# A change to a kernel

A Trainium2 kernel in raw Bass. Each change is traced through the code before it is run; then its result is given, and at the end why.

## The inputs

From the reference program:

~~~python
kernel_name = 'mk_dlrm_tower_d1_rec_r8_613f3c'
~~~

The reference program's inputs, by name, type and shape:

~~~text
dense_ctx: float32 [2048, 16]
ids: int32 [2048, 32]
tbl_0: float32 [12500, 16]
tbl_1: float32 [125000, 16]
tbl_2: float32 [1250, 16]
tbl_3: float32 [1250, 16]
tbl_4: float32 [1000, 16]
tbl_5: float32 [1250, 16]
tbl_6: float32 [1250, 16]
tbl_7: float32 [1000, 16]
tbl_8: float32 [12500, 16]
tbl_9: float32 [1250, 16]
tbl_10: float32 [1250, 16]
tbl_11: float32 [1000, 16]
tbl_12: float32 [12500, 16]
tbl_13: float32 [1000, 16]
tbl_14: float32 [1250, 16]
tbl_15: float32 [12500, 16]
tbl_16: float32 [12500, 16]
tbl_17: float32 [125000, 16]
tbl_18: float32 [1000, 16]
tbl_19: float32 [12500, 16]
tbl_20: float32 [1000, 16]
tbl_21: float32 [1250, 16]
tbl_22: float32 [1000, 16]
tbl_23: float32 [125000, 16]
tbl_24: float32 [12500, 16]
tbl_25: float32 [12500, 16]
tbl_26: float32 [1000, 16]
tbl_27: float32 [1000, 16]
tbl_28: float32 [1250, 16]
tbl_29: float32 [1000, 16]
tbl_30: float32 [125000, 16]
tbl_31: float32 [1000, 16]
W_top1: float32 [208, 512]
b_top1: float32 [512]
W_top2: float32 [512, 256]
b_top2: float32 [256]
W_top3: float32 [256, 1]
L0_rec_W0: float32 [32, 32, 64]
L0_rec_W1: float32 [32, 64, 64]
L0_rec_W2: float32 [32, 64, 64]
~~~

## The kernel

This version passes the check below. Lines that stand in the diff are not repeated here, as marked.

~~~python
import concourse.bass as bass
from concourse import mybir
from contextlib import ExitStack
BATCH, FIELDS, DIM, HID = 2048, 32, 16, 64
P = 128
BLOCK = P
BLOCKS = BATCH // BLOCK
BANK = 512
GROUP_D = BANK // BLOCK
GROUPS = DIM // GROUP_D
STEP = 2 * BANK
STEPS_PER_BLOCK = GROUPS // 2
COLS = DIM * BLOCK
FIELD_GROUP = P // DIM
FIELD_GROUPS = FIELDS // FIELD_GROUP
SCRATCH_DMAS = 2
DUP = 2 * FIELDS
DELTAS = [(1, 2), (2, 4), (9, 2), (0, 4), (16, 4)]
SYMMETRIC = 3
T0 = len(DELTAS)
T1 = FIELDS // 2
LOAD = 4
LOADS = T1 // LOAD
assert LOAD == 4
POOL_EVERY = 4
# ... lines 26 to 37 stand in the diff
    F32, I32 = mybir.dt.float32, mybir.dt.int32
    ALU, ACT, AX = mybir.AluOpType, mybir.ActivationFunctionType, mybir.AxisListType
    scratch = nc.dram_tensor("x0_rows", (BLOCKS, DUP, COLS), F32, kind="Internal")
    def x0_rows(block, row, column, pattern):
        return bass.AP(scratch, block * (DUP * COLS) + (row * COLS + column), pattern)
    ctx = ExitStack()
    with ctx:
        def sb(name, shape, dt=F32):
            return ctx.enter_context(nc.sbuf_tensor(name, shape, dt))
        def pb(name, shape, dt=F32):
            return ctx.enter_context(nc.psum_tensor(name, shape, dt))
        def sem(name):
            return ctx.enter_context(nc.semaphore(name))
        ident = sb("ident", [P, P])
        fold = sb("fold", [P, HID])
        w0 = sb("w0", [P, T0, HID])
        w0_mirror = sb("w0_mirror", [P, SYMMETRIC, HID])
        wk = [sb("w1_sb", [P, T1, HID]), sb("w2_sb", [P, T1, HID])]
        wt1 = sb("wt1", [P, 2, TOP1])
        wt2 = sb("wt2", [P, TOP1 // P, TOP2])
        wt3 = sb("wt3", [P, TOP2 // P, 1])
# ... lines 59 to 105 stand in the diff
        y_done, y_ready = sem("y_done"), sem("y_ready")
        LAST = BLOCKS - 1
# ... lines 108 to 141 stand in the diff
                sp.dma_start(dst, src).then_inc(w_in, 16)
# ... lines 143 to 196 stand in the diff
            pool.wait_ge(ident_ready, 1)
            nc.gpsimd.affine_select(out=ident[:, :], in_=ident[:, :], compare_op=ALU.not_equal, fill=1.0, base=0,
                                    pattern=[[-1, P]], channel_multiplier=1).then_inc(ident_ready, 1)
            pool.wait_ge(idx_first_in, 16)
            for f in range(FIELDS):
                gather(f, idx_first[:, f:f + 1], first_gathered)
            for n, base in enumerate((0, -HID)):
# ... lines 204 to 261 stand in the diff
            nc.vector.tensor_tensor(out=w0[:, 0:SYMMETRIC, :], in0=w0[:, 0:SYMMETRIC, :], in1=w0_mirror[:, :, :],
                                    op=ALU.add).then_inc(w0_ready, 1)
            def layer0(step, parity):
                dve.wait_ge(quad_in, 16 * (step + 1))
                for t in range(T0):
                    dve.wait_ge(rot_in[t], 16 * (step + 1))
                    if not (isinstance(step, int) and step * T0 + t < RING_0):
# ... lines 269 to 319 stand in the diff
                if n < 2:
                    for operand, ready in ((xp[n], xp_ready[n]), (xs[n], xs_ready[n])):
                        for ab in range(2):
                            for dst in (0, HID):
                                ins = nc.scalar.activation(operand[dst:dst + HID, ab * BANK:(ab + 1) * BANK],
                                                           acc[bank][HID * ab:HID * ab + HID, :], ACT.Relu)
                        ins.then_inc(ready, 1)
# ... lines 327 to 393 stand in the diff
                                           z[:, ab * BANK:(ab + 1) * BANK], start=first, stop=last)
                ins.then_inc(used, 1)
            def layer0(step, parity, bank):
# ... lines 397 to 404 stand in the diff
                        contract(bank, wk[number - 1][:, j, :], zp[:, k_p, :], j == 0, j == T1 - 1, zp_used)
                        k_p += 1
                    else:
# ... lines 408 to 473 stand in the diff
    from concourse.bass_utils import run_bass_kernel_spmd
    def plain(name):
        return np.ascontiguousarray(inputs[name])
    W0 = plain("L0_rec_W0")
    m = np.arange(FIELDS)[:, None, None]
    delta = np.array([[first + by * i for first, by in DELTAS] for i in range(4)])[None, :, :]
    other = (m + delta) % FIELDS
    arrays = {"dense_t": np.ascontiguousarray(plain("dense_ctx").T), "ids": plain("ids")}
    for f in range(FIELDS):
        arrays[f"tbl_{f}"] = plain(f"tbl_{f}")
    arrays["w0a"] = np.ascontiguousarray(W0[m, other].reshape(P, T0, HID))
    arrays["w0b"] = np.ascontiguousarray(W0[other, m][:, :, :SYMMETRIC].reshape(P, SYMMETRIC, HID))
    for n in (1, 2):
        w = plain(f"L0_rec_W{n}").reshape(T1, P, HID)
        arrays[f"w{n}"] = np.ascontiguousarray(w.transpose(1, 0, 2))
    arrays["w_top1"] = plain("W_top1")
    arrays["b_top1"] = np.ascontiguousarray(plain("b_top1").reshape(TOP1 // P, P).T)
    arrays["w_top2"] = plain("W_top2")
    arrays["b_top2"] = np.ascontiguousarray(plain("b_top2").reshape(TOP2 // P, P).T)
    arrays["w_top3"] = plain("W_top3")
    nc = bacc.Bacc("TRN2", target_bir_lowering=False, num_devices=1)
    aps = {name: nc.dram_tensor(name, a.shape, mybir.dt.from_np(a.dtype), kind="ExternalInput").ap()
           for name, a in arrays.items()}
    out = nc.dram_tensor("out", (1, BATCH), mybir.dt.float32, kind="ExternalOutput").ap()
    build(nc, aps["dense_t"], aps["ids"], [aps[f"tbl_{f}"] for f in range(FIELDS)], aps["w0a"], aps["w0b"],
          aps["w1"], aps["w2"], aps["w_top1"], aps["b_top1"], aps["w_top2"], aps["b_top2"], aps["w_top3"], out)
    r = run_bass_kernel_spmd(nc, [arrays], core_ids=[0])
    return r.results[0]["out"].reshape(BATCH, 1)
~~~

## The check

Each version is built for the chip and then run in the instruction-level simulator with its race detector on. The run must end, and the outputs must be finite and agree with the reference within bounds. A version can fail by a data race, a semaphore race, a deadlock, NaN or inf, wrong values, a read of memory that it has not written, or a refusal by the build. The simulator fills memory that was never written with NaN and refuses most reads of bytes that still belong to an earlier tile.

## Change 1, to the kernel above

~~~diff
--- before.py
+++ after.py
@@ -26,12 +26,13 @@
 POOL_TILES = [j for j in range(T1) if j % POOL_EVERY == POOL_EVERY - 1]
 DVE_TILES = [j for j in range(T1) if j % POOL_EVERY != POOL_EVERY - 1]
 NV, NP = len(DVE_TILES), len(POOL_TILES)
-RING_V, RING_0, RING_P = 6, 2, NP
-EARLY = 20
-LATE = FIELDS - EARLY
+assert LOAD == POOL_EVERY
+RING_V, RING_0, RING_P = 3, 2, NP
+TWICE = T1 // 2
+PART = FIELDS // 2
 TOP1, TOP2 = 512, 256
 Z_COLS = 3 * HID
-CHUNK = BANK
+REST = Z_COLS - P
 def odd_tiles(j):
     return (j + 1) // 2
 def build(nc, dense_t, ids, tables, w0a, w0b, w1, w2, w_top1, b_top1, w_top2, b_top2, w_top3, out):
@@ -59,47 +60,47 @@
         bt1 = sb("bt1", [P, TOP1 // P])
         bt2 = sb("bt2", [P, TOP2 // P])
         idx_first = sb("idx_first", [P, FIELDS], I32)
-        idx_early = sb("idx_early", [P, EARLY], I32)
-        idx_late = sb("idx_late", [P, LATE], I32)
+        idx = [sb("idx_a", [P, PART], I32), sb("idx_b", [P, PART], I32)]
         emb = sb("emb", [P, FIELDS, DIM])
         x0t = sb("x0t", [P, FIELD_GROUPS, BLOCK])
         x0_quad = sb("x0_quad", [P, STEP])
         x0_rot = sb("x0_rot", [P, T0, STEP])
-        spread = sb("spread", [P, T1, STEP])
+        spread_twice = [sb("spread_even", [P, TWICE, STEP]), sb("spread_odd", [P, TWICE, STEP])]
+        spread_once = sb("spread_once", [P, T1 - TWICE, STEP])
+        def spread(j, parity):
+            return (spread_twice[parity], j) if j < TWICE else (spread_once, j - TWICE)
         xs = [sb("x1_sb", [P, STEP]), sb("x2_sb", [P, STEP])]
         z0 = sb("z0", [P, RING_0, STEP])
         zv = sb("zv", [P, RING_V, STEP])
         zp = sb("zp", [P, RING_P, STEP])
         act_out = [sb(f"act_out{n}", [P, STEPS_PER_BLOCK * GROUP_D, BLOCK]) for n in range(3)]
-        pooled = sb("pooled", [P, 3, BATCH])
-        top_z = spread[:, 0:1, :].rearrange("p a (t n) -> p (a t) n", t=2)
-        top_h1 = spread[:, 1:3, :].rearrange("p a (t n) -> p (a t) n", t=2)
-        top_h2 = spread[:, 3:4, :].rearrange("p a (t n) -> p (a t) n", t=2)
-        top_y = spread[0:1, 4:6, :].rearrange("p a n -> p (a n)")
-        dense = spread[:, 6:8, :].rearrange("p a n -> p (a n)")
+        pooled = sb("pooled", [P, 3, BLOCK])
+        top_z = sb("top_z", [P, 2, BLOCK])
+        top_h1 = sb("top_h1", [P, TOP1 // P, BLOCK])
+        top_h2 = sb("top_h2", [P, TOP2 // P, BLOCK])
+        top_y = sb("top_y", [1, BLOCK])
         acc = [pb("acc0", [P, BANK]), pb("acc1", [P, BANK])]
         xp = [pb("x1_ps", [P, STEP]), pb("x2_ps", [P, STEP])]
         pt = pb("pt", [P, FIELD_GROUPS, BLOCK])
-        top_ps = pb("top_ps", [P, BANK])
+        top_ps = pb("top_ps", [P, TOP1 // P, BLOCK])
         w_in = sem("w_in")
-        idx_first_in, idx_early_in, idx_late_in = sem("idx_first_in"), sem("idx_early_in"), sem("idx_late_in")
-        first_gathered, early_gathered, late_gathered = sem("first_gathered"), sem("early_gathered"), sem("late_gathered")
+        idx_first_in, idx_in = sem("idx_first_in"), [sem("idx_a_in"), sem("idx_b_in")]
+        first_gathered, gathered = sem("first_gathered"), [sem("gathered_a"), sem("gathered_b")]
         scratch_written = sem("scratch_written")
         quad_in = sem("quad_in")
         rot_in = [sem(f"rot_in{t}") for t in range(T0)]
         full_in = [sem(f"full_in{g}") for g in range(LOADS)]
         half_in = [sem(f"half_in{g}") for g in range(LOADS)]
-        dense_in = sem("dense_in")
-        out_written = sem("out_written")
+        dense_in, out_written = sem("dense_in"), sem("out_written")
         ident_ready, fold_ready, w0_ready = sem("ident_ready"), sem("fold_ready"), sem("w0_ready")
-        transposed, x0t_ready = sem("transposed"), sem("x0t_ready")
+        transposed, x0t_ready = [sem("transposed_a"), sem("transposed_b")], sem("x0t_ready")
         spread_ready = sem("spread_ready")
         z0_ready, zv_ready, zp_ready = sem("z0_ready"), sem("zv_ready"), sem("zp_ready")
         z0_used, zv_used, zp_used = sem("z0_used"), sem("zv_used"), sem("zp_used")
         xp_ready = [sem("x1_ps_ready"), sem("x2_ps_ready")]
         xs_ready = [sem("x1_sb_ready"), sem("x2_sb_ready")]
         evacuated = sem("evacuated")
-        pooled_ready = [sem(f"pooled_ready{n}") for n in range(3)]
+        pooled_ready = sem("pooled_ready")
         fold_done, top_z_ready = sem("fold_done"), sem("top_z_ready")
         h1_done, h1_ready = sem("h1_done"), sem("h1_ready")
         h2_done, h2_ready = sem("h2_done"), sem("h2_ready")
@@ -108,34 +109,36 @@
         block = ctx.enter_context(nc.Block())
         @block.sync
         def _(sp):
-            def load_operands0(b, h, step):
-                sp.wait_ge(z0_ready, step * T0)
+            ids_b = ids.rearrange("(n p) f -> n p f", p=BLOCK)
+            def load_idx(part, b):
+                sp.dma_start(idx[part][:, :], ids_b[b, :, part * PART:(part + 1) * PART]).then_inc(idx_in[part], 16)
+            def load_quad(b, h):
                 sp.dma_start(x0_quad[:, :], x0_rows(b, 0, h * STEP, [[COLS, FIELDS], [0, 4], [1, STEP]])
                              ).then_inc(quad_in, 16)
-                for t, (first, by) in enumerate(DELTAS):
-                    sp.dma_start(x0_rot[:, t, :],
-                                 x0_rows(b, first, h * STEP, [[COLS, FIELDS], [by * COLS, 4], [1, STEP]])
-                                 ).then_inc(rot_in[t], 16)
+            def load_rot(b, h, t):
+                first, by = DELTAS[t]
+                sp.dma_start(x0_rot[:, t, :],
+                             x0_rows(b, first, h * STEP, [[COLS, FIELDS], [by * COLS, 4], [1, STEP]])
+                             ).then_inc(rot_in[t], 16)
             def load_spread(b, h, g):
-                for odd in range(2):
+                tiles, at = spread(LOAD * g, h)
+                for odd in (1, 0):
                     rows = HID // 2 if odd else HID
                     for field in range(2):
-                        j = LOAD * g + odd
-                        sp.dma_start(spread[HID * field:HID * field + rows, j:j + LOAD - 1:2, :],
-                                     x0_rows(b, 2 * j + field, h * STEP,
+                        sp.dma_start(tiles[HID * field:HID * field + rows, at + odd:at + odd + LOAD - 1:2, :],
+                                     x0_rows(b, 2 * (LOAD * g + odd) + field, h * STEP,
                                              [[0, rows], [4 * COLS, LOAD // 2], [1, STEP]])
                                      ).then_inc((half_in if odd else full_in)[g], 16)
             def write_scratch(b):
                 for half in range(2):
                     sp.dma_start(x0_rows(b, half * FIELDS, 0, [[BLOCK, P], [FIELD_GROUP * COLS, FIELD_GROUPS], [1, BLOCK]]),
                                  x0t[:, :, :]).then_inc(scratch_written, 16)
-            ids_b = ids.rearrange("(n p) f -> n p f", p=BLOCK)
             sp.dma_start(idx_first[:, :], ids_b[0, :, :]).then_inc(idx_first_in, 16)
-            sp.dma_start(idx_early[:, :], ids_b[1, :, 0:EARLY]).then_inc(idx_early_in, 16)
-            sp.dma_start(idx_late[:, :], ids_b[1, :, EARLY:FIELDS]).then_inc(idx_late_in, 16)
+            load_idx(0, 1)
+            load_idx(1, 1)
             for dst, src in ((w0[:, :, :], w0a), (w0_mirror[:, :, :], w0b), (wk[0][:, :, :], w1),
                              (wk[1][:, :, :], w2), (wt1[:, 0, :], w_top1[0:P, :]),
-                             (wt1[0:Z_COLS + DIM - P, 1, :], w_top1[P:Z_COLS + DIM, :]),
+                             (wt1[0:REST + DIM, 1, :], w_top1[P:Z_COLS + DIM, :]),
                              (wt2[:, :, :], w_top2.rearrange("(t p) n -> p t n", p=P)),
                              (wt3[:, 0, :], w_top3[0:P, :]), (wt3[:, 1, :], w_top3[P:2 * P, :]),
                              (bt1[:, :], b_top1), (bt2[:, :], b_top2)):
@@ -143,54 +146,75 @@
             sp.wait_ge(x0t_ready, 1)
             write_scratch(0)
             sp.wait_ge(scratch_written, 16 * SCRATCH_DMAS)
-            load_operands0(0, 0, 0)
+            load_quad(0, 0)
+            for t in range(T0):
+                load_rot(0, 0, t)
             for g in range(LOADS):
                 load_spread(0, 0, g)
-            load_operands0(0, 1, 1)
-            def half(i, h, last=False, more=True):
+            sp.wait_ge(gathered[0], 16 * PART)
+            load_idx(0, 2)
+            sp.wait_ge(z0_ready, T0)
+            load_quad(0, 1)
+            for t in range(T0):
+                load_rot(0, 1, t)
+            def half(i, h):
                 s = 2 * i + h
-                nb, nh = (i, 1) if h == 0 else (i + 1, 0)
-                if h == 1 and not last:
-                    load_operands0(i + 1, 1, 2 * i + 3)
-                if not (last and h == 1):
-                    for g in range(LOADS):
-                        sp.wait_ge(zp_used, NP * (2 * s + 1) + (g + 1))
-                        load_spread(nb, nh, g)
-                        if h == 0 and g == 0 and more:
-                            sp.wait_ge(early_gathered, 16 * EARLY * (i + 1))
-                            sp.dma_start(idx_early[:, :], ids_b[i + 2, :, 0:EARLY]).then_inc(idx_early_in, 16)
-                if h == 0 and not last:
-                    sp.wait_ge(x0t_ready, i + 2)
-                    write_scratch(i + 1)
+                next_b, next_h = (i, 1) if h == 0 else (i + 1, 0)
+                more = not (isinstance(i, int) and i >= LAST)
+                if h == 1 and not more:
+                    return
+                for g in range(TWICE // LOAD):
+                    if not (isinstance(s, int) and s == 0):
+                        sp.wait_ge(zp_used, NP * (2 * s - 1) + (g + 1))
+                    load_spread(next_b, next_h, g)
+                if h == 0:
+                    if not (isinstance(i, int) and i == 0):
+                        if not (isinstance(i, int) and i == 1):
+                            sp.wait_ge(h1_done, i - 1)
+                        sp.dma_start(top_z[REST:REST + DIM, 1, :], dense_t[:, bass.ds((i - 1) * BLOCK, BLOCK)]
+                                     ).then_inc(dense_in, 16)
+                    if not (isinstance(i, int) and i >= LAST - 1):
+                        sp.wait_ge(gathered[1], 16 * PART * (i + 1))
+                        load_idx(1, i + 2)
                     if more:
-                        sp.wait_ge(late_gathered, 16 * LATE * (i + 1))
-                        sp.dma_start(idx_late[:, :], ids_b[i + 2, :, EARLY:FIELDS]).then_inc(idx_late_in, 16)
-                    sp.wait_ge(scratch_written, 16 * SCRATCH_DMAS * (i + 2))
-                    load_operands0(i + 1, 0, 2 * i + 2)
-            with sp.Fori(0, LAST - 1) as i:
-                half(i, 0)
-                half(i, 1)
-            half(LAST - 1, 0, more=False)
-            half(LAST - 1, 1, more=False)
-            half(LAST, 0, last=True, more=False)
-            sp.wait_ge(zp_used, NP * 4 * BLOCKS)
-            sp.dma_start(dense[Z_COLS - P:Z_COLS - P + DIM, :], dense_t).then_inc(dense_in, 16)
-            for c in range(BATCH // CHUNK):
-                sp.wait_ge(y_ready, c + 1)
-                sp.dma_start(out[:, c * CHUNK:(c + 1) * CHUNK], top_y[:, c * CHUNK:(c + 1) * CHUNK]
-                             ).then_inc(out_written, 16)
-            sp.wait_ge(out_written, 16 * (BATCH // CHUNK))
+                        sp.wait_ge(x0t_ready, i + 2)
+                        write_scratch(i + 1)
+                        sp.wait_ge(scratch_written, 16 * SCRATCH_DMAS * (i + 2))
+                if more:
+                    sp.wait_ge(z0_ready, T0 * (s + 2))
+                    load_quad(i + 1, h)
+                    for t in range(2):
+                        load_rot(i + 1, h, t)
+                for g in range(TWICE // LOAD, LOADS):
+                    sp.wait_ge(zp_used, NP * (2 * s + 1) + (g + 1))
+                    load_spread(next_b, next_h, g)
+                if more:
+                    for t in range(2, T0):
+                        load_rot(i + 1, h, t)
+                if h == 1 and not (isinstance(i, int) and i >= LAST - 2):
+                    sp.wait_ge(gathered[0], 16 * PART * (i + 2))
+                    load_idx(0, i + 3)
+            half(0, 0)
+            half(0, 1)
+            with sp.Fori(1, LAST - 2) as i:
+                half(i, 0)
+                half(i, 1)
+            for i in range(LAST - 2, LAST + 1):
+                half(i, 0)
+                half(i, 1)
+            sp.wait_ge(h1_done, LAST)
+            sp.dma_start(top_z[REST:REST + DIM, 1, :], dense_t[:, LAST * BLOCK:BATCH]).then_inc(dense_in, 16)
+            sp.wait_ge(out_written, 16 * BLOCKS)
         @block.gpsimd
         def _(pool):
-            def gather(f, idx, gathered):
+            def gather(f, idx_ap, done):
                 nc.gpsimd.indirect_dma_start(emb[:, f, :], None, tables[f],
-                                             bass.IndirectOffsetOnAxis(ap=idx, axis=0)).then_inc(gathered, 16)
-            def early(f):
-                gather(f, idx_early[:, f:f + 1], early_gathered)
-            def late(f):
-                gather(EARLY + f, idx_late[:, f:f + 1], late_gathered)
-            def product(layer, run, k):
-                nc.gpsimd.tensor_tensor(out=zp[:, k, :], in0=spread[:, POOL_TILES[k], :], in1=xs[layer - 1][:, :],
+                                             bass.IndirectOffsetOnAxis(ap=idx_ap, axis=0)).then_inc(done, 16)
+            def gather_part(part, n):
+                gather(part * PART + n, idx[part][:, n:n + 1], gathered[part])
+            def product(layer, j, k, parity):
+                tiles, at = spread(j, parity)
+                nc.gpsimd.tensor_tensor(out=zp[:, k, :], in0=tiles[:, at, :], in1=xs[layer - 1][:, :],
                                         op=ALU.mult).then_inc(zp_ready, 1)
             nc.gpsimd.memset(ident[:, :], 0.0).then_inc(ident_ready, 1)
             nc.gpsimd.memset(fold[:, :], 0.0).then_inc(fold_ready, 1)
@@ -204,58 +228,48 @@
                 pool.wait_ge(fold_ready, n + 1)
                 nc.gpsimd.affine_select(out=fold[:, :], in_=fold[:, :], compare_op=ALU.not_equal, fill=1.0, base=base,
                                         pattern=[[-1, HID]], channel_multiplier=1).then_inc(fold_ready, 1)
-            pool.wait_ge(idx_early_in, 16)
-            pool.wait_ge(idx_late_in, 16)
-            pool.wait_ge(transposed, 1)
-            for f in range(EARLY - NP):
-                early(f)
-            pool.wait_ge(xs_ready[0], 1)
-            for k in range(NP):
-                pool.wait_ge(spread_ready, odd_tiles(POOL_TILES[k]))
-                product(1, 0, k)
-                early(EARLY - NP + k)
-            def half(i, h, last=False, more=True):
+            for part in range(2):
+                pool.wait_ge(idx_in[part], 16)
+                pool.wait_ge(transposed[part], 1)
+                for n in range(PART):
+                    gather_part(part, n)
+            pool.wait_ge(transposed[0], 2)
+            pool.wait_ge(idx_in[0], 32)
+            def half(i, h):
                 s = 2 * i + h
-                if h == 0 and not last:
-                    for f in range(LATE - NP):
-                        late(f)
-                if h == 1 and more:
-                    for f in range(NP, EARLY - 2 * NP):
-                        early(f)
-                for k in range(NP):
-                    if h == 0 and not last:
-                        late(LATE - NP + k)
-                    if h == 1 and more:
-                        early(EARLY - 2 * NP + k)
+                last = isinstance(i, int) and i == LAST
+                more = not (isinstance(i, int) and i >= LAST - 1)
+                if more:
+                    for n in range(PART - 2 * NP):
+                        gather_part(h, n)
+                for k, j in enumerate(POOL_TILES):
+                    if more:
+                        gather_part(h, PART - 2 * NP + k)
                     if k == 0:
                         pool.wait_ge(xs_ready[1], s + 1)
                     pool.wait_ge(zp_used, NP * (2 * s) + k + 1)
-                    product(2, 2 * s + 1, k)
+                    product(2, j, k, h)
                 if last and h == 1:
                     return
-                pool.wait_ge(xs_ready[0], s + 2)
-                for k in range(NP):
+                for k, j in enumerate(POOL_TILES):
+                    if k == 0:
+                        pool.wait_ge(xs_ready[0], s + 2)
+                    if k == NP - 1 and more and (h == 0 or not (isinstance(i, int) and i == LAST - 2)):
+                        pool.wait_ge(transposed[1 - h], i + (2 if h == 0 else 3))
+                        pool.wait_ge(idx_in[1 - h], 16 * (i + (2 if h == 0 else 3)))
                     pool.wait_ge(zp_used, NP * (2 * s + 1) + k + 1)
-                    if h == 0 and more and k == 1:
-                        pool.wait_ge(transposed, i + 2)
-                        pool.wait_ge(idx_early_in, 16 * (i + 2))
-                    if h == 1 and more and k == NP - 1:
-                        pool.wait_ge(idx_late_in, 16 * (i + 2))
-                    pool.wait_ge(spread_ready, T1 // 2 * (s + 1) + odd_tiles(POOL_TILES[k]))
-                    product(1, 2 * s + 2, k)
-                    if h == 0 and more and k > 0:
-                        if k == 1:
-                            early(0)
-                        early(k)
-                    if h == 1 and more:
-                        early(EARLY - NP + k)
-            with pool.Fori(0, LAST - 1) as i:
-                half(i, 0)
-                half(i, 1)
-            half(LAST - 1, 0, more=False)
-            half(LAST - 1, 1, more=False)
-            half(LAST, 0, last=True, more=False)
-            half(LAST, 1, last=True, more=False)
+                    pool.wait_ge(spread_ready, T1 // 2 * (s + 1) + odd_tiles(j))
+                    product(1, j, k, 1 - h)
+                    if more:
+                        gather_part(h, PART - NP + k)
+            half(0, 0)
+            half(0, 1)
+            with pool.Fori(1, LAST - 2) as i:
+                half(i, 0)
+                half(i, 1)
+            for i in range(LAST - 2, LAST + 1):
+                half(i, 0)
+                half(i, 1)
         @block.vector
         def _(dve):
             dve.wait_ge(w_in, 16 * 11)
@@ -269,51 +283,62 @@
                         dve.wait_ge(z0_used, step * T0 + (t + 1 - RING_0))
                     nc.vector.tensor_tensor(out=z0[:, (parity * T0 + t) % RING_0, :], in0=x0_quad[:, :],
                                             in1=x0_rot[:, t, :], op=ALU.mult).then_inc(z0_ready, 1)
-            def layer(number, step, run):
+            def layer(number, step, parity, run, all_tiles=False):
                 dve.wait_ge(xp_ready[number - 1], step + 1)
-                for k, j in enumerate(DVE_TILES):
-                    if not (isinstance(run, int) and run * NV + k < RING_V):
-                        dve.wait_ge(zv_used, run * NV + (k + 1 - RING_V))
+                k = 0
+                for j in range(T1) if all_tiles else DVE_TILES:
                     if number == 1 and j % 2:
                         dve.wait_ge(spread_ready, step * (T1 // 2) + odd_tiles(j))
                     elif number == 1:
                         dve.wait_ge(full_in[j // LOAD], 32 * (step + 1))
-                    nc.vector.tensor_tensor(out=zv[:, k % RING_V, :], in0=xp[number - 1][:, :], in1=spread[:, j, :],
-                                            op=ALU.mult).then_inc(zv_ready, 1)
+                    tiles, at = spread(j, parity)
+                    if j in POOL_TILES:
+                        slot, ready = zp[:, POOL_TILES.index(j), :], zp_ready
+                    else:
+                        if not (isinstance(run, int) and run * NV + k < RING_V):
+                            dve.wait_ge(zv_used, run * NV + (k + 1 - RING_V))
+                        slot, ready = zv[:, k % RING_V, :], zv_ready
+                        k += 1
+                    nc.vector.tensor_tensor(out=slot, in0=xp[number - 1][:, :], in1=tiles[:, at, :],
+                                            op=ALU.mult).then_inc(ready, 1)
             def pool_dims(n, i, runs=None):
                 dve.wait_ge(evacuated, runs or 6 * i + (3, 5, 7)[n])
-                nc.vector.tensor_reduce(out=pooled[:, n, bass.ds(i * BLOCK, BLOCK)],
-                                        in_=act_out[n][:, :, :].rearrange("p d b -> p b d"),
-                                        axis=AX.X, op=ALU.add).then_inc(pooled_ready[n], 1)
+                if n == 0 and not (isinstance(i, int) and i == 0):
+                    dve.wait_ge(fold_done, i)
+                nc.vector.tensor_reduce(out=pooled[:, n, :], in_=act_out[n][:, :, :].rearrange("p d b -> p b d"),
+                                        axis=AX.X, op=ALU.add).then_inc(pooled_ready, 1)
             layer0(0, 0)
-            layer(1, 0, 0)
-            def body(i, last=False):
+            layer(1, 0, 0, 0, all_tiles=True)
+            def body(i):
+                last = isinstance(i, int) and i == LAST
                 layer0(2 * i + 1, 1)
-                layer(2, 2 * i, 4 * i + 1)
-                layer(1, 2 * i + 1, 4 * i + 2)
+                layer(2, 2 * i, 0, 4 * i + 1)
+                layer(1, 2 * i + 1, 1, 4 * i + 2)
                 pool_dims(0, i)
                 if not last:
                     layer0(2 * i + 2, 0)
-                layer(2, 2 * i + 1, 4 * i + 3)
+                layer(2, 2 * i + 1, 1, 4 * i + 3)
                 pool_dims(1, i)
                 if not last:
-                    layer(1, 2 * i + 2, 4 * i + 4)
+                    layer(1, 2 * i + 2, 0, 4 * i + 4)
                 pool_dims(2, i, 6 * BLOCKS if last else None)
-            with dve.Fori(0, LAST) as i:
+            body(0)
+            with dve.Fori(1, LAST) as i:
                 body(i)
-            body(LAST, last=True)
+            body(LAST)
         @block.scalar
         def _(act):
             def copy_x0t(b):
-                act.wait_ge(transposed, b + 1)
+                act.wait_ge(transposed[1], b + 1)
                 if not (isinstance(b, int) and b == 0):
                     act.wait_ge(scratch_written, 16 * SCRATCH_DMAS * b)
                 nc.scalar.activation(x0t[:, :, :], pt[:, :, :], ACT.Copy).then_inc(x0t_ready, 1)
-            def spread_halves(step, g):
+            def spread_halves(step, parity, g):
                 act.wait_ge(half_in[g], 32 * (step + 1))
                 for j in range(LOAD * g + 1, LOAD * g + LOAD, 2):
+                    tiles, at = spread(j, parity)
                     for q in (0, HID):
-                        ins = nc.scalar.activation(spread[q + 32:q + 64, j, :], spread[q:q + 32, j, :], ACT.Copy)
+                        ins = nc.scalar.activation(tiles[q + 32:q + 64, at, :], tiles[q:q + 32, at, :], ACT.Copy)
                     ins.then_inc(spread_ready, 1)
             def evacuate(n, bank, consumed, count, h):
                 act.wait_ge(consumed, count)
@@ -327,67 +352,71 @@
                 nc.scalar.activation(act_out[n][:, h * GROUP_D:(h + 1) * GROUP_D, :],
                                      acc[bank][:, :].rearrange("p (d b) -> p d b", d=GROUP_D),
                                      ACT.Relu).then_inc(evacuated, 1)
+            def top_z_out(b):
+                act.wait_ge(fold_done, b + 1)
+                nc.scalar.activation(top_z[:, 0, :], top_ps[:, 0, :], ACT.Copy)
+                nc.scalar.activation(top_z[0:REST, 1, :], top_ps[0:REST, 1, :], ACT.Copy).then_inc(top_z_ready, 1)
+            def top_h1_out(b):
+                act.wait_ge(h1_done, b + 1)
+                for t in range(TOP1 // P):
+                    ins = nc.scalar.activation(top_h1[:, t, :], top_ps[:, t, :], ACT.Relu, bias=bt1[:, t:t + 1])
+                ins.then_inc(h1_ready, 1)
+            def top_h2_out(b):
+                act.wait_ge(h2_done, b + 1)
+                for t in range(TOP2 // P):
+                    ins = nc.scalar.activation(top_h2[:, t, :], top_ps[:, t, :], ACT.Relu, bias=bt2[:, t:t + 1])
+                ins.then_inc(h2_ready, 1)
+            def top_y_out(b):
+                act.wait_ge(y_done, b + 1)
+                if not (isinstance(b, int) and b == 0):
+                    act.wait_ge(out_written, 16 * b)
+                nc.scalar.activation(top_y[0:1, :], top_ps[0:1, 0, :], ACT.Copy).then_inc(y_ready, 1)
+                act.wait_ge(y_ready, b + 1)
+                act.dma_start(out[:, bass.ds(b * BLOCK, BLOCK)], top_y[0:1, :]).then_inc(out_written, 16)
             copy_x0t(0)
-            spread_halves(0, 0)
+            spread_halves(0, 0, 0)
             evacuate(0, 0, z0_used, T0, 0)
             for g in range(1, LOADS):
-                spread_halves(0, g)
-            def half(i, h, last=False):
+                spread_halves(0, 0, g)
+            def half(i, h):
                 s = 2 * i + h
+                first, last = isinstance(i, int) and i == 0, isinstance(i, int) and i == LAST
                 end = last and h == 1
                 evacuate(1, (1 + 3 * h) % 2, zp_used, NP * (2 * s + 1), h)
                 if not end:
                     evacuate(0, (2 + 3 * h) % 2, z0_used, T0 * (s + 2), 1 - h)
-                    for g in range(LOADS - 1):
-                        spread_halves(s + 1, g)
                     if h == 0 and not last:
                         copy_x0t(i + 1)
+                    for g in range(TWICE // LOAD):
+                        spread_halves(s + 1, 1 - h, g)
+                if not first:
+                    (top_z_out if h == 0 else top_h2_out)(i - 1)
                 evacuate(2, (3 + 3 * h) % 2, zp_used, NP * (2 * s + 2), h)
                 if not end:
-                    spread_halves(s + 1, LOADS - 1)
-            with act.Fori(0, LAST) as i:
-                half(i, 0)
-                half(i, 1)
-            half(LAST, 0, last=True)
-            half(LAST, 1, last=True)
-            act.wait_ge(zp_used, NP * 4 * BLOCKS)
-            act.wait_ge(dense_in, 16)
-            for c in range(BATCH // CHUNK):
-                cs = slice(c * CHUNK, (c + 1) * CHUNK)
-                rows = Z_COLS - P
-                act.wait_ge(fold_done, c + 1)
-                if c > 0:
-                    act.wait_ge(h1_done, c * (TOP1 // P))
-                nc.scalar.activation(top_z[:, 0, :], acc[0][:, :], ACT.Copy)
-                nc.scalar.activation(top_z[0:rows, 1, :], acc[1][0:rows, :], ACT.Copy)
-                nc.scalar.activation(top_z[rows:rows + DIM, 1, :], dense[rows:rows + DIM, cs], ACT.Copy
-                                     ).then_inc(top_z_ready, 1)
-                for t in range(TOP1 // P):
-                    act.wait_ge(h1_done, c * (TOP1 // P) + t + 1)
-                    if c > 0 and t == 0:
-                        act.wait_ge(h2_done, c * (TOP2 // P))
-                    nc.scalar.activation(top_h1[:, t, :], xp[t // 2][:, (t % 2) * BANK:(t % 2 + 1) * BANK],
-                                         ACT.Relu, bias=bt1[:, t:t + 1]).then_inc(h1_ready, 1)
-                for t in range(TOP2 // P):
-                    act.wait_ge(h2_done, c * (TOP2 // P) + t + 1)
-                    if c > 0 and t == 0:
-                        act.wait_ge(y_done, c)
-                    nc.scalar.activation(top_h2[:, t, :], [top_ps, pt][t][:, :] if t == 0 else
-                                         pt[:, :, :].rearrange("p g b -> p (g b)"),
-                                         ACT.Relu, bias=bt2[:, t:t + 1]).then_inc(h2_ready, 1)
-                act.wait_ge(y_done, c + 1)
-                nc.scalar.activation(top_y[0:1, cs], top_ps[0:1, :], ACT.Copy).then_inc(y_ready, 1)
+                    for g in range(TWICE // LOAD, LOADS):
+                        spread_halves(s + 1, 1 - h, g)
+                if not first:
+                    (top_h1_out if h == 0 else top_y_out)(i - 1)
+            half(0, 0)
+            half(0, 1)
+            with act.Fori(1, LAST) as i:
+                half(i, 0)
+                half(i, 1)
+            half(LAST, 0)
+            half(LAST, 1)
+            for stage in (top_z_out, top_h1_out, top_h2_out, top_y_out):
+                stage(LAST)
         @block.tensor
         def _(pe):
-            def transpose_block(b):
-                by_group = emb[:, :, :].rearrange("p (g m) d -> p g (m d)", g=FIELD_GROUPS)
+            by_group = emb[:, :, :].rearrange("p (g m) d -> p g (m d)", g=FIELD_GROUPS)
+            def transpose_part(part, b):
                 if not (isinstance(b, int) and b == 0):
-                    pe.wait_ge(early_gathered, 16 * EARLY * b)
-                    pe.wait_ge(late_gathered, 16 * LATE * b)
-                    pe.wait_ge(x0t_ready, b)
-                for g in range(FIELD_GROUPS):
+                    pe.wait_ge(gathered[part], 16 * PART * b)
+                    if part == 0:
+                        pe.wait_ge(x0t_ready, b)
+                for g in range(part * FIELD_GROUPS // 2, (part + 1) * FIELD_GROUPS // 2):
                     ins = nc.tensor.transpose(pt[:, g, :], by_group[:, g, :], ident[:, :])
-                ins.then_inc(transposed, 1)
+                ins.then_inc(transposed[part], 1)
             def contract(bank, weights, z, first, last, used):
                 for ab in range(2):
                     ins = nc.tensor.matmul(acc[bank][64 * ab:64 * ab + 64, :], weights,
@@ -397,8 +426,9 @@
                 for t in range(T0):
                     pe.wait_ge(z0_ready, step * T0 + (t + 1))
                     contract(bank, w0[:, t, :], z0[:, (parity * T0 + t) % RING_0, :], t == 0, t == T0 - 1, z0_used)
-            def layer(number, run, bank, between=None):
+            def layer(number, run, bank, between=()):
                 k_v = k_p = 0
+                between = dict(between)
                 for j in range(T1):
                     if j in POOL_TILES:
                         pe.wait_ge(zp_ready, run * NP + (k_p + 1))
@@ -408,66 +438,76 @@
                         pe.wait_ge(zv_ready, run * NV + (k_v + 1))
                         contract(bank, wk[number - 1][:, j, :], zv[:, k_v % RING_V, :], j == 0, j == T1 - 1, zv_used)
                         k_v += 1
-                    if j == 1 and between is not None:
-                        transpose_block(between)
+                    if j in between:
+                        work, b = between[j]
+                        work(b)
+            def top_fold(b):
+                pe.wait_ge(pooled_ready, 3 * (b + 1))
+                if not (isinstance(b, int) and b == 0):
+                    pe.wait_ge(y_ready, b)
+                nc.tensor.matmul(top_ps[0:HID, 0, :], fold[:, :], pooled[:, 0, :], start=True, stop=True)
+                nc.tensor.matmul(top_ps[HID:P, 0, :], fold[:, :], pooled[:, 1, :], start=True, stop=True)
+                nc.tensor.matmul(top_ps[0:HID, 1, :], fold[:, :], pooled[:, 2, :], start=True, stop=True
+                                 ).then_inc(fold_done, 1)
+            def top_h1_mm(b):
+                pe.wait_ge(dense_in, 16 * (b + 1))
+                pe.wait_ge(top_z_ready, b + 1)
+                for t in range(TOP1 // P):
+                    nc.tensor.matmul(top_ps[:, t, :], wt1[:, 0, t * P:(t + 1) * P], top_z[:, 0, :],
+                                     start=True, stop=False)
+                    ins = nc.tensor.matmul(top_ps[:, t, :], wt1[0:REST + DIM, 1, t * P:(t + 1) * P],
+                                           top_z[0:REST + DIM, 1, :], start=False, stop=True)
+                ins.then_inc(h1_done, 1)
+            def top_h2_mm(b):
+                pe.wait_ge(h1_ready, b + 1)
+                for u in range(TOP2 // P):
+                    for t in range(TOP1 // P):
+                        ins = nc.tensor.matmul(top_ps[:, u, :], wt2[:, t, u * P:(u + 1) * P], top_h1[:, t, :],
+                                               start=(t == 0), stop=(t == TOP1 // P - 1))
+                ins.then_inc(h2_done, 1)
+            def top_y_mm(b):
+                pe.wait_ge(h2_ready, b + 1)
+                for u in range(TOP2 // P):
+                    ins = nc.tensor.matmul(top_ps[0:1, 0, :], wt3[:, u, :], top_h2[:, u, :],
+                                           start=(u == 0), stop=(u == TOP2 // P - 1))
+                ins.then_inc(y_done, 1)
             pe.wait_ge(ident_ready, 2)
             pe.wait_ge(first_gathered, 16 * FIELDS)
-            transpose_block(0)
+            transpose_part(0, 0)
+            transpose_part(1, 0)
             pe.wait_ge(w0_ready, 1)
             layer0(0, 0, 0)
             layer(1, 0, 1)
-            def half(i, h, last=False):
+            transpose_part(0, 1)
+            def half(i, h):
                 s = 2 * i + h
+                first, last = isinstance(i, int) and i == 0, isinstance(i, int) and i == LAST
                 end = last and h == 1
                 if not end:
                     pe.wait_ge(evacuated, 3 * s + 1)
                     layer0(s + 1, 1 - h, (2 + 3 * h) % 2)
+                if h == 0 and not last:
+                    transpose_part(1, i + 1)
                 pe.wait_ge(evacuated, 3 * s + 2)
-                layer(2, 2 * s + 1, (3 + 3 * h) % 2)
+                top = [] if first else [(3, ((top_fold, top_h2_mm)[h], i - 1))]
+                layer(2, 2 * s + 1, (3 + 3 * h) % 2, top)
                 if not end:
                     pe.wait_ge(evacuated, 3 * s + 3)
-                    layer(1, 2 * s + 2, (4 + 3 * h) % 2, i + 1 if h == 0 and not last else None)
-            with pe.Fori(0, LAST) as i:
-                half(i, 0)
-                half(i, 1)
-            half(LAST, 0, last=True)
-            half(LAST, 1, last=True)
-            pe.wait_ge(evacuated, 6 * BLOCKS)
-            pe.wait_ge(fold_ready, 3)
-            for n in range(3):
-                pe.wait_ge(pooled_ready[n], BLOCKS)
-            rows = Z_COLS + DIM - P
-            for c in range(BATCH // CHUNK):
-                cs = slice(c * CHUNK, (c + 1) * CHUNK)
-                if c > 0:
-                    pe.wait_ge(top_z_ready, c)
-                nc.tensor.matmul(acc[0][0:HID, :], fold[:, :], pooled[:, 0, cs], start=True, stop=True)
-                nc.tensor.matmul(acc[0][HID:P, :], fold[:, :], pooled[:, 1, cs], start=True, stop=True)
-                nc.tensor.matmul(acc[1][0:HID, :], fold[:, :], pooled[:, 2, cs], start=True, stop=True
-                                 ).then_inc(fold_done, 1)
-                pe.wait_ge(top_z_ready, c + 1)
-                for t in range(TOP1 // P):
-                    if c > 0:
-                        pe.wait_ge(h1_ready, (c - 1) * (TOP1 // P) + t + 1)
-                    dst = xp[t // 2][:, (t % 2) * BANK:(t % 2 + 1) * BANK]
-                    nc.tensor.matmul(dst, wt1[:, 0, t * P:(t + 1) * P], top_z[:, 0, :], start=True, stop=False)
-                    nc.tensor.matmul(dst, wt1[0:rows, 1, t * P:(t + 1) * P], top_z[0:rows, 1, :],
-                                     start=False, stop=True).then_inc(h1_done, 1)
-                if c > 0:
-                    pe.wait_ge(y_ready, c)
-                for u in range(TOP2 // P):
-                    dst = top_ps[:, :] if u == 0 else pt[:, :, :].rearrange("p g b -> p (g b)")
-                    for t in range(TOP1 // P):
-                        if u == 0:
-                            pe.wait_ge(h1_ready, c * (TOP1 // P) + t + 1)
-                        ins = nc.tensor.matmul(dst, wt2[:, t, u * P:(u + 1) * P], top_h1[:, t, :],
-                                               start=(t == 0), stop=(t == TOP1 // P - 1))
-                    ins.then_inc(h2_done, 1)
-                for u in range(TOP2 // P):
-                    pe.wait_ge(h2_ready, c * (TOP2 // P) + u + 1)
-                    ins = nc.tensor.matmul(top_ps[0:1, :], wt3[:, u, :], top_h2[:, u, :],
-                                           start=(u == 0), stop=(u == TOP2 // P - 1))
-                ins.then_inc(y_done, 1)
+                    top = [] if first else [(3, ((top_h1_mm, top_y_mm)[h], i - 1))]
+                    if h == 1 and not (isinstance(i, int) and i >= LAST - 1):
+                        top.append((7, (lambda b: transpose_part(0, b), i + 2)))
+                    layer(1, 2 * s + 2, (4 + 3 * h) % 2, top)
+            half(0, 0)
+            half(0, 1)
+            with pe.Fori(1, LAST - 1) as i:
+                half(i, 0)
+                half(i, 1)
+            for i in (LAST - 1, LAST):
+                half(i, 0)
+                half(i, 1)
+            top_y_mm(LAST - 1)
+            for stage in (top_fold, top_h1_mm, top_h2_mm, top_y_mm):
+                stage(LAST)
 def kernel(**inputs):
     import numpy as np
     import concourse.bacc as bacc
~~~

### Trace

1. Hunks in order.
   - Constants: RING_V 6→3, EARLY/LATE become PART=16, TWICE=8, REST=64.
   - Buffers: `spread` splits into `spread_twice[2]` (tiles 0-7, by step parity) and `spread_once` (tiles 8-15). `pooled` shrinks to one block, the top buffers become their own tensors, and `top_ps` is viewed as 4x128.
   - Semaphores: `idx_in`, `gathered` and `transposed` become pairs, and `pooled_ready` becomes one.
   - SP: new `load_quad`, `load_rot`, changed `load_spread`; the order and waits in `half` change, and the dense load is per block.
   - Pool: gathers in halves, products through `spread(j, parity)`, run 0 products removed.
   - DVE: run 0 does all 16 tiles, with the pool tiles going into `zp`; `pool_dims` waits on `fold_done`.
   - ACT: per-block top stages, and the output DMA is issued from ACT.
   - PE: split transposes, top matmuls inside `layer`, and the final wait on `fold_ready` removed.

2. SBUF bytes per partition.
   - ident 512, fold 256, w0 1280, mirror 768, wk 8192, wt1 4096, wt2 4096, wt3/bt1/bt2 32, idx 256, emb 2048, x0t 2048. Subtotal 23584.
   - quad 4096, rot 20480, spread_twice 65536, spread_once 32768, xs 8192, z0 8192, zv 12288, zp 16384, act_out 12288. Subtotal 180224.
   - pooled 1536, top_z 1024, h1 2048, h2 1024, y 512. Subtotal 6144.
   - The total is 209952 against about 208 KiB, so about 2,900 bytes remain and padding of the few small tensors fits.
   - PSUM: acc 2 + xp 4 + pt 1 + top_ps 1 = 8 banks.

3. Slices of `load_spread`. For g=1, at=4 and odd=1, the slice `5:8:2` gives tiles 5 and 7. The source rows are 2*5+field with step 4 rows, so 10 and 14, matching tiles 5 and 7. For g=3, `spread(12, h)` gives at=4 in `spread_once`, in bounds.

4. Are the destination bytes free when step s+1 is loaded?
   - For g in 0..1, `sp.wait_ge(zp_used, NP * (2 * s - 1) + (g + 1))`. The buffer of parity s+1 was last read in step s-1, whose layer 2 is run 2s-1. PE takes tiles in order, so count 4(2s-1)+g+1 means tile 4g+3 and all before it were consumed.
   - s=1: the wait is for 5, run 1, pool tile 0. At s=0 parity 1 is fresh.
   - For g=2,3 the count 4(2s+1)+g+1 covers step s. The bytes are free in both cases.

5. Does the semaphore for the arrival still identify the load? Both parities share `full_in[g]` and `half_in[g]`, and two DMAs per step give each 32. The DVE waits `full_in[j // LOAD], 32 * (step + 1)`. Trace from the start:
   - SP issues `load_spread(0, 0, g)`: two DMAs bound for `full_in[0]`, values up to 32.
   - SP waits `gathered[0]` 256. The pool needs `idx_in[0]` and `transposed[0]`, and neither involves the spread loads.
   - SP waits `z0_ready` 5. DVE `layer0(0, 0)` waits `quad_in` and `rot_in[t]`, and PE `layer0` supplies `z0_used`. No wait on `full_in` comes before it.
   - SP enters `half(0, 0)`, where the `zp_used` wait is skipped for s == 0, and issues `load_spread(0, 1, 0)`: two more DMAs onto `full_in[0]`.
   Nothing on that chain shows that the first pair finished.

6. Does being on one queue close it? The Trainium skill's page "DMA: Bandwidth & Descriptors" says completion is not FIFO per issuing engine, and that two DMAs in flight on one semaphore let the later one's early engine completions fill the earlier one's count. The wait for 32 by DVE `layer(1, 0, 0, 0, all_tiles=True)` can be met by increments of the step 1 load. The same holds for `act.wait_ge(half_in[0], 32)`. No line closes this question.

7. A middle step, s=4, loading step 5. The g=0 wait is `zp_used` >= 29, in layer 2 of step 3. The step 4 load was issued in the previous half. Its arrival is waited for by DVE `layer(1, 4, ...)`, which follows `layer(2, 3, ...)`. SP's last `z0_ready` wait was 5*(3+2)=25, i.e. `layer0(4)`; DVE issues that before layer 1 of step 4. The wait for 30 comes after these g=0,1 loads in the half. So step 4's load is unproven again. For g=2,3, `zp_used` 4*9+3 is from layer 2 of step 4, behind layer 1 of step 4, so those groups are ordered. In the earlier kernel every group used this later wait, which kept its semaphore clean.

8. quad and rot: `load_quad(i + 1, h)` waits `z0_ready` T0*(s+2). The products of step s+1 have then consumed both `quad_in` and `rot_in`, and the load for step s+2 is alone on each semaphore. `idx_in` reloads follow `gathered` of the previous block, hence its own wait. Both are clean.

9. `zp_ready` changes producer: DVE for run 0, the pool from run 1. The pool's first product waits `xs_ready[1]` 1, which ACT gives after `zp_used` 4, so all four DVE increments came earlier.

10. Removed `fold_ready` wait: the last `affine_select` on `fold` precedes every pool product on the same queue. PE consumes `zp_ready` from those products before `top_fold(0)` in half(1, 0). Each Q7 core finishes its own share of N before N+1, so the fold write is covered.

11. Top chain. `top_fold(b)` waits `y_ready` b, `top_h1_mm` waits `top_z_ready`, `top_h2_mm` waits `h1_ready`, and `top_y_mm` waits `h2_ready`. The single bank of `top_ps` alternates between PE and ACT. The dense DMA for b waits `h1_done` b, so `top_z[64:80, 1]` has been read. `pooled[:, 0]` is guarded by `fold_done`.

12. Deadlock test at i=1: `top_fold(0)` needs `pooled_ready` 3; `pool_dims(2, 0)` needs `evacuated` 7, ACT's first evacuation in half(1, 0), which needs only layer 1 of step 2. `pool_dims(0, 1)` needs `fold_done` 1, which layer 2 of step 2 yields. No cycle is visible.

13. Weighing: space, slot reuse, top chain and producers hold. The one fault is the shared `full_in[g]`/`half_in[g]` for g=0,1, with two steps' loads outstanding, present from the first trip in every schedule's ordering. A stale read of the spread tile would be its consequence. The forecast is a semaphore race, with the caveat that a detector treating one queue's DMAs as ordered would accept it.

Verdict before the run: it fails with a semaphore race (chance of passing: 27 in 100).

### Result

The version failed with a semaphore race.

~~~text
SemaphoreRace: SP (I-101) increments semaphore 118:half_in0 from 32 to 48 and is not ordered after Activation (I-2097)'s wait for it >= 32, which can be met by SP (I-76) (incremented it to 16), SP (I-77) (incremented it to 32) and also by SP (I-77) (incremented it to 32) and this update: on hardware the wait may pass after either.
~~~

## Trying a fix

Step 5 of the trace found this fault: Activation's `half_in[0]` wait for 32 counts SP's I-76 and I-77, while SP's I-101, from `load_spread(0, 1, 0)`, raises `half_in0` from 32 to 48 unordered. Each parity buffer needs its own arrival semaphores; `full_in` has the same slip.

~~~diff
--- before.py
+++ after.py
@@ -90,6 +90,6 @@
         quad_in = sem("quad_in")
         rot_in = [sem(f"rot_in{t}") for t in range(T0)]
-        full_in = [sem(f"full_in{g}") for g in range(LOADS)]
-        half_in = [sem(f"half_in{g}") for g in range(LOADS)]
+        full_in = [[sem(f"full_in{p}_{g}") for g in range(LOADS)] for p in range(2)]
+        half_in = [[sem(f"half_in{p}_{g}") for g in range(LOADS)] for p in range(2)]
         dense_in, out_written = sem("dense_in"), sem("out_written")
         ident_ready, fold_ready, w0_ready = sem("ident_ready"), sem("fold_ready"), sem("w0_ready")
@@ -129,5 +129,5 @@
                                      x0_rows(b, 2 * (LOAD * g + odd) + field, h * STEP,
                                              [[0, rows], [4 * COLS, LOAD // 2], [1, STEP]])
-                                     ).then_inc((half_in if odd else full_in)[g], 16)
+                                     ).then_inc((half_in if odd else full_in)[h][g], 16)
             def write_scratch(b):
                 for half in range(2):
@@ -291,5 +291,5 @@
                         dve.wait_ge(spread_ready, step * (T1 // 2) + odd_tiles(j))
                     elif number == 1:
-                        dve.wait_ge(full_in[j // LOAD], 32 * (step + 1))
+                        dve.wait_ge(full_in[parity][j // LOAD], 16 * (step + 2 - parity))
                     tiles, at = spread(j, parity)
                     if j in POOL_TILES:
@@ -335,5 +335,5 @@
                 nc.scalar.activation(x0t[:, :, :], pt[:, :, :], ACT.Copy).then_inc(x0t_ready, 1)
             def spread_halves(step, parity, g):
-                act.wait_ge(half_in[g], 32 * (step + 1))
+                act.wait_ge(half_in[parity][g], 16 * (step + 2 - parity))
                 for j in range(LOAD * g + 1, LOAD * g + LOAD, 2):
                     tiles, at = spread(j, parity)
~~~

Steps s and s+1 now count apart. The load of step s+2 for groups 0 and 1 waits for `zp_used` in run 2s+1, behind every arrival wait of step s. The count `16 * (step + 2 - parity)` gives 32, 32, 64, 64 for steps 0 to 3, matching two DMAs per use. Eight more semaphores should fit. The main risk is a second fault that the first hid, perhaps the removed `fold_ready` wait; passing is likelier. Chance of passing: 82 in 100.

The patched version passed the check.

The run confirms that separate counts per parity remove the race and that no second fault shows in the check; the patched version was not run on a chip. The patch cures the fault, adds no order and keeps the early loads of groups 0 and 1. Splitting groups 2 and 3 as well was not needed, since their loads already wait for layer 2 of the previous step. The `full_in` hunks were not tested alone.

## Why change 1 failed

The deciding rule is in the Trainium skill's page "DMA: Bandwidth & Descriptors": DMAs in flight that share a semaphore can fill each other's count, and one issuing queue does not order completion. The race is real on a chip too (not run there): ACT or DVE could read stale tile bytes. The old kernel used `NP * (2 * s + 1) + (g + 1)` for every group, which put each load behind the earlier arrival wait.

The trace in hindsight. Steps 5 and 6 decided it, and step 7 rightly extends it to later trips. Step 12 is false in "`evacuated` 7, ACT's first evacuation in half(1, 0), which needs only layer 1 of step 2". The count is 1 before the halves, 4 after half(0, 0) and 7 after half(0, 1), so the seventh is the last evacuation of half(0, 1), after `zp_used` 16, layer 2 of step 1. Its finding of no cycle still stands. The patched version keeps the shared order of slots, the top chain and the dropped `fold_ready` wait, so its pass supports the closings in steps 2, 4 and 8 to 12 as far as the check goes. The doubt in step 13 about a detector that orders one queue is settled: it does not order these loads' increments of one semaphore.

To carry over. When double buffering lets a load be issued a step earlier, check that the next load's increments of each arrival semaphore are ordered after the previous load's wait, or after the increments which that wait counts: a free destination does not prove that the previous load's wait has passed, and one issuing queue does not order the completions.
